# A change to a kernel

A Trainium2 kernel in Tile for eight cores. Each change is traced through the code before it is run; then its result is given, and at the end why.

## The inputs

From the reference program:

~~~python
kernel_name = 'mk_flamingo_gated_d1_seqx_r4_1186a5'
~~~

The reference program's inputs, by name, type and shape, before any split over the cores:

~~~text
x: bfloat16 [32, 256, 256]
ctx_2048: bfloat16 [32, 77, 512]
g_xattn: bfloat16 [1]
g_ffn: bfloat16 [1]
L0_xattn_Wq: bfloat16 [256, 1024]
L0_xattn_Wkv: bfloat16 [512, 2048]
L0_xattn_null_kv: bfloat16 [2, 64]
L0_xattn_Wout: bfloat16 [1024, 256]
L0_xattn_ln_scale: bfloat16 [256]
L0_xattn_ln_bias: bfloat16 [256]
L0_ffn_Wr: bfloat16 [256, 32]
L0_ffn_br: bfloat16 [32]
L0_ffn_Wg_s: bfloat16 [256, 128]
L0_ffn_bg_s: bfloat16 [128]
L0_ffn_Wu_s: bfloat16 [256, 128]
L0_ffn_bu_s: bfloat16 [128]
L0_ffn_Wd_s: bfloat16 [128, 256]
L0_ffn_bd_s: bfloat16 [256]
L0_ffn_Wg: bfloat16 [32, 256, 128]
L0_ffn_bg: bfloat16 [32, 128]
L0_ffn_Wu: bfloat16 [32, 256, 128]
L0_ffn_bu: bfloat16 [32, 128]
L0_ffn_Wd: bfloat16 [32, 128, 256]
L0_ffn_bd: bfloat16 [32, 256]
~~~

## The kernel

This version passes the check below.

~~~python
import concourse.bass as bass
import concourse.tile as tile
from concourse import mybir
from concourse.kernels.custom_comms.mesh import tile_mesh_allgather_device
BF = mybir.dt.bfloat16
F32 = mybir.dt.float32
ALU = mybir.AluOpType
ACTF = mybir.ActivationFunctionType
AX = mybir.AxisListType
def input_shard_spec():
    ax = ("core_a", "core_b", "hbm")
    return {"x": (ax, None, None), "ctx_2048": (ax, None, None)}
def kernel(tc, ins, outs):
    nc = tc.nc
    ins = {k: v[tuple(slice(None) for _ in v.shape)] for k, v in ins.items()}
    out = outs[0][:, :, :]
    NB, J = 4, 78
    with (
        tc.sbuf_pool(name="per", bufs=1) as per,
        tc.sbuf_pool(name="rot", bufs=2) as rot,
        tc.psum_pool(name="ps", bufs=1) as ps,
        tc.tile_pool(name="dr", bufs=1, space=bass.MemoryType.DRAM) as dr,
    ):
        NBUF = {"w": 3, "a": 2, "x": 1, "y0": 1, "y1": 1}
        rings = {"w": [0, ["w"]], "a": [0, ["a", "y0", "a", "y1", "x"]]}
        marks = set()
        def P(ring, shape, dt, name):
            r = rings[ring]
            tag = r[1][r[0] % len(r[1])]
            r[0] += 1
            return ps.tile(shape, dt, tag=tag, bufs=NBUF[tag], name=name)
        def W(shape, dt=F32, name="w"):
            return P("w", shape, dt, name)
        def A(shape, dt=F32, name="a"):
            return P("a", shape, dt, name)
        cx = per.tile([77, 4, 512], BF, tag="cx", name="cx")
        cv = ins["ctx_2048"].rearrange("b m c -> m b c")
        nc.sync.dma_start(out=cx[:, :, 0:256], in_=cv[:, :, 0:256])
        nc.sync.dma_start(out=cx[:, :, 256:512], in_=cv[:, :, 256:512])
        nkt = per.tile([128, 1], BF, name="nkt")
        nkd = ins["L0_xattn_null_kv"].rearrange("t (d o) -> t d o", o=1)
        nc.scalar.dma_start(out=nkt[0:64, :], in_=nkd[0])
        nc.scalar.dma_start(out=nkt[64:128, :], in_=nkd[0])
        xs = per.tile([128, 8, 256], BF, name="xs")
        xv = ins["x"].rearrange("b (s p) d -> p (b s) d", p=128)
        wkv = per.tile([128, 4, 2048], BF, tag="wkv", name="wkv")
        wkv_d = ins["L0_xattn_Wkv"].rearrange("(k p) f -> p k f", p=128)
        nc.sync.dma_start(out=wkv[:, :, 0:256], in_=wkv_d[:, :, 0:256])
        nc.sync.dma_start(out=xs[:, 0:2], in_=xv[:, 0:2])
        nc.sync.dma_start(out=wkv[:, :, 256:512], in_=wkv_d[:, :, 256:512])
        nc.sync.dma_start(out=wkv[:, :, 512:1024], in_=wkv_d[:, :, 512:1024])
        wq = per.tile([128, 2, 1024], BF, name="wq")
        nc.sync.dma_start(out=wq[:], in_=ins["L0_xattn_Wq"].rearrange("(k p) f -> p k f", p=128))
        V = per.tile([J, NB, 16, 65], BF, name="V")
        nc.gpsimd.memset(V[:, :, :, 64:65], 1.0)
        nvd = ins["L0_xattn_null_kv"][1:2, :].unsqueeze(1).to_broadcast([1, 64, 64])
        nc.sync.dma_start(out=wkv[:, :, 1024:1536], in_=wkv_d[:, :, 1024:1536])
        nc.sync.dma_start(out=wkv[:, :, 1536:2048], in_=wkv_d[:, :, 1536:2048])
        nc.sync.dma_start(out=V[77:78, :, :, 0:64].rearrange("p b h d -> p (b h) d"), in_=nvd)
        nc.sync.dma_start(out=xs[:, 2:8], in_=xv[:, 2:8])
        wo = per.tile([128, 8, 256], BF, name="wo")
        nc.sync.dma_start(out=wo[:], in_=ins["L0_xattn_Wout"].rearrange("(k p) f -> p k f", p=128))
        gg = per.tile([128, 2], BF, name="gg")
        nc.sync.dma_start(out=gg[:, 0:1], in_=ins["g_xattn"].unsqueeze(0).to_broadcast([128, 1]))
        nc.sync.dma_start(out=gg[:, 1:2], in_=ins["g_ffn"].unsqueeze(0).to_broadcast([128, 1]))
        lsb = per.tile([128, 2, 256], BF, name="lsb")
        nc.sync.dma_start(out=lsb[:, 0, :], in_=ins["L0_xattn_ln_scale"].unsqueeze(0).to_broadcast([128, 256]))
        nc.sync.dma_start(out=lsb[:, 1, :], in_=ins["L0_xattn_ln_bias"].unsqueeze(0).to_broadcast([128, 256]))
        brb = per.tile([128, 32], BF, name="brb")
        nc.sync.dma_start(out=brb[:], in_=ins["L0_ffn_br"].unsqueeze(0).to_broadcast([128, 32]))
        wr = per.tile([128, 2, 32], BF, name="wr")
        nc.sync.dma_start(out=wr[:], in_=ins["L0_ffn_Wr"].rearrange("(p k) e -> p k e", k=2))
        bias_n = per.tile([66, 128], BF, name="bias_n")
        nc.sync.dma_start(out=bias_n[0:32, :], in_=ins["L0_ffn_bg"])
        nc.sync.dma_start(out=bias_n[32:33, :], in_=ins["L0_ffn_bg_s"].unsqueeze(0))
        nc.sync.dma_start(out=bias_n[33:65, :], in_=ins["L0_ffn_bu"])
        nc.sync.dma_start(out=bias_n[65:66, :], in_=ins["L0_ffn_bu_s"].unsqueeze(0))
        wg = per.tile([128, 33, 2, 128], BF, name="wg")
        wu = per.tile([128, 33, 2, 128], BF, name="wu")
        wd = per.tile([128, 33, 256], BF, name="wd")
        nc.sync.dma_start(out=wg[:, 32], in_=ins["L0_ffn_Wg_s"].rearrange("(p k) i -> p k i", k=2))
        nc.sync.dma_start(out=wu[:, 32], in_=ins["L0_ffn_Wu_s"].rearrange("(p k) i -> p k i", k=2))
        nc.sync.dma_start(out=wd[:, 32], in_=ins["L0_ffn_Wd_s"])
        bda = per.tile([33, 256], BF, name="bda")
        nc.sync.dma_start(out=bda[0:32, :], in_=ins["L0_ffn_bd"])
        nc.sync.dma_start(out=bda[32:33, :], in_=ins["L0_ffn_bd_s"].unsqueeze(0))
        for s in range(0, 32, 8):
            nc.sync.dma_start(out=wg[:, s:s + 8], in_=ins["L0_ffn_Wg"][s:s + 8].rearrange("e (p k) i -> p e k i", k=2))
            nc.sync.dma_start(out=wu[:, s:s + 8], in_=ins["L0_ffn_Wu"][s:s + 8].rearrange("e (p k) i -> p e k i", k=2))
            nc.sync.dma_start(out=wd[:, s:s + 8], in_=ins["L0_ffn_Wd"][s:s + 8].rearrange("e i h -> i e h"))
        zero = per.tile([128, 512], BF, name="zero")
        nc.vector.memset(zero[:], 0.0)
        warm = W([128, 512], name="warm")
        for _ in range(8):
            nc.tensor.matmul(warm[:], lhsT=zero[:, 0:128], rhs=zero[:], start=True, stop=True)
        ident = per.tile([128, 128], BF, name="ident")
        nc.vector.memset(ident[:], 0.0)
        nc.gpsimd.affine_select(out=ident[:], in_=ident[:], compare_op=ALU.not_equal, fill=1.0,
                                base=0, pattern=[[-1, 128]], channel_multiplier=1)
        mhalf = per.tile([128, 2], F32, name="mhalf")
        nc.vector.memset(mhalf[:], -0.5)
        wT = per.tile([33, 1024], BF, name="wT")
        wdram = dr.tile([32, 1024], BF, name="wdram")
        xnT = per.tile([128, 2, 1024], BF, name="xnT")
        x1 = per.tile([128, 8, 256], F32, name="x1")
        cT = per.tile([128, 4, NB * 77], BF, name="cT")
        kT = per.tile([128, 8, NB, J], BF, name="kT")
        sel = per.tile([128, 8, J], BF, name="sel")
        mwide = per.tile([128, 8, 128], BF, name="mwide")
        bgu = per.tile([128, 66], F32, name="bgu")
        bgh = per.tile([128, 33], F32, name="bgh")
        tg = per.tile([128, 2], F32, name="tg")
        ls2 = per.tile([128, 256], F32, name="ls2")
        lb2 = per.tile([128, 256], F32, name="lb2")
        nc.vector.memset(sel[:], 0.0)
        nc.vector.memset(mwide[:], 0.0)
        nc.vector.memset(wT[32:33, :], 1.0)
        def const1():
            for base in (0, -64):
                nc.gpsimd.affine_select(out=sel[:], in_=sel[:], compare_op=ALU.not_equal, fill=-1.0,
                                        base=base, pattern=[[-1, 8], [0, J]], channel_multiplier=1)
        def const2():
            nc.scalar.activation(out=tg[:], in_=gg[:], func=ACTF.Tanh)
            nc.vector.tensor_scalar(out=ls2[:], in0=lsb[:, 0, :], scalar1=tg[:, 0:1], scalar2=None, op0=ALU.mult)
            nc.vector.tensor_scalar(out=lb2[:], in0=lsb[:, 1, :], scalar1=tg[:, 0:1], scalar2=None, op0=ALU.mult)
        def biasT():
            pb = A([128, 66], BF, name="pb")
            nc.tensor.transpose(out=pb[:], in_=bias_n[:], identity=ident[0:66, 0:66])
            nc.vector.tensor_copy(out=bgu[:], in_=pb[:])
            nc.vector.tensor_scalar(out=bgh[:], in0=pb[:, 0:33], scalar1=0.5, scalar2=None, op0=ALU.mult)
        pows = [None]
        def ln_stats(src, n, eps, tag):
            st = rot.tile([128, n, 6], F32, tag=tag + "st", name="st")
            mv = rot.tile([128, n, 2], F32, tag=tag + "mv", name="mv", bufs=4)
            rs = rot.tile([128, n], F32, tag=tag + "rs", name="rs", bufs=4)
            for i, s in enumerate(src):
                nc.vector.bn_stats(out=st[:, i, :], in_=s)
                nc.vector.bn_aggr(out=mv[:, i, :], in_=st[:, i, :])
            nc.gpsimd.tensor_scalar(out=rs[:], in0=mv[:, :, 1], scalar1=float(eps), scalar2=None, op0=ALU.add)
            pows[0] = nc.gpsimd.tensor_tensor(out=rs[:], in0=rs[:], in1=mhalf[:, 0:n], op=ALU.pow)
            return mv, rs
        def ln1_stats(b):
            mv, rs = ln_stats([xs[:, 2 * b + i, :] for i in range(2)], 2, 1e-5, "l1")
            xn = rot.tile([128, 2, 256], BF, tag="xn", name="xn")
            for i in range(2):
                nc.vector.tensor_scalar(out=xn[:, i, :], in0=xs[:, 2 * b + i, :], scalar1=mv[:, i, 0:1],
                                        scalar2=rs[:, i:i + 1], op0=ALU.subtract, op1=ALU.mult)
            xns[b] = xn
        xns = {}
        def ln1(b):
            xn = xns[b]
            pt = A([128, 2, 256], BF, name="pt")
            for i in range(2):
                for k in range(2):
                    nc.tensor.transpose(out=pt[:, k, i * 128:(i + 1) * 128], in_=xn[:, i, k * 128:(k + 1) * 128],
                                        identity=ident[:])
            nc.vector.tensor_copy(out=xnT[:, :, b * 256:(b + 1) * 256], in_=pt[:])
        def ctxT():
            nc.vector.tensor_copy(out=kT[:, :, :, 77], in_=nkt[:].unsqueeze(2).to_broadcast([128, 8, NB]))
            for kk in range(2):
                pc = W([128, 2, NB, 78], BF, name="pc")
                for k in range(2):
                    for b in range(NB):
                        c0 = (2 * kk + k) * 128
                        nc.tensor.transpose(out=pc[:, k, b, 0:77], in_=cx[:, b, c0:c0 + 128], identity=ident[0:77, 0:77])
                nc.scalar.copy(out=cT[:, 2 * kk:2 * kk + 2].rearrange("p k (b j) -> p (k b) j", j=77),
                               in_=pc[:, :, :, 0:77].rearrange("p k b j -> p (k b) j"))
        def kproj(m):
            pk = W([128, NB, 77], name="pk")
            for k in range(4):
                mm = nc.tensor.matmul(pk[:].rearrange("p b j -> p (b j)"), lhsT=wkv[:, k, m * 128:(m + 1) * 128],
                                 rhs=cT[:, k], start=k == 0, stop=k == 3)
            nc.scalar.copy(out=kT[:, m, :, 0:77], in_=pk[:])
            return mm
        def vproj0(hh):
            pv = W([77, 512], name="pv")
            for k in range(4):
                nc.tensor.matmul(pv[:], lhsT=cT[:, k, 0:77], rhs=wkv[:, k, 1024 + hh * 512:1024 + (hh + 1) * 512],
                                 start=k == 0, stop=k == 3)
            nc.scalar.copy(out=V[0:77, 0, hh * 8:(hh + 1) * 8, 0:64], in_=pv[:].rearrange("p (h d) -> p h d", h=8))
        def vproj(c, hh):
            r0, nr = c * 128, (128, 103)[c]
            pv = W([128, 512], name="pv")
            for k in range(4):
                nc.tensor.matmul(pv[0:nr, :], lhsT=cT[:, k, 77 + r0:77 + r0 + nr],
                                 rhs=wkv[:, k, 1024 + hh * 512:1024 + (hh + 1) * 512], start=k == 0, stop=k == 3)
            vs = rot.tile([128, 512], BF, tag="vs", name="vs")
            nc.scalar.copy(out=vs[0:nr, :], in_=pv[0:nr, :])
            for b in range(1, 4):
                lo, hi = max(r0, (b - 1) * 77), min(r0 + nr, b * 77)
                if lo < hi:
                    nc.sync.dma_start(out=V[lo - (b - 1) * 77:hi - (b - 1) * 77, b, hh * 8:(hh + 1) * 8, 0:64],
                                      in_=vs[lo - r0:hi - r0, :].rearrange("p (h d) -> p h d", h=8))
        qTs = {}
        def qproj(b, j):
            if j == 0:
                qTs[b] = rot.tile([128, 8, 256], BF, tag="qT", name="qT", bufs=3)
            pq = A([128, 2, 256], name="pq")
            for i in range(2):
                m = 2 * j + i
                for k in range(2):
                    nc.tensor.matmul(pq[:, i, :], lhsT=wq[:, k, m * 128:(m + 1) * 128],
                                     rhs=xnT[:, k, b * 256:(b + 1) * 256], start=k == 0, stop=k == 1)
            nc.scalar.mul(out=qTs[b][:, 2 * j:2 * j + 2, :], in_=pq[:], mul=0.125)
        def attn(b):
            for j in range(4):
                qproj(b, j)
                yield
            qT = qTs[b]
            mT = rot.tile([128, 256], BF, tag="mT", name="mT")
            for tt in range(2):
                t = 2 * b + tt
                for q in range(2):
                    ss = [A([128, 4, J], name="s%d" % o) for o in range(2)]
                    for i in range(4):
                        p = 4 * q + i
                        for o in range(2):
                            nc.tensor.matmul(ss[o][:, i, :], lhsT=qT[64 * o:64 * o + 64, p, tt * 128:(tt + 1) * 128],
                                             rhs=kT[64 * o:64 * o + 64, p, b, :], start=True, stop=True)
                    for o in range(2):
                        nc.vector.reduce_max(out=mwide[:, t, 64 * o + 4 * q:64 * o + 4 * q + 4], in_=ss[o][:], axis=AX.X)
                    yield
            pm = A([128, 256], BF, name="pm")
            for tt in range(2):
                nc.tensor.transpose(out=pm[:, tt * 128:(tt + 1) * 128], in_=mwide[:, 2 * b + tt, :], identity=ident[:])
            nc.vector.tensor_copy(out=mT[:], in_=pm[:])
            yield
            eT = rot.tile([J, 8, 2, 256], BF, tag="eT", name="eT")
            for q in range(4):
                ss = [A([J, 512], name="sT%d" % o) for o in range(2)]
                for i in range(2):
                    p = 2 * q + i
                    for o in range(2):
                        nc.tensor.matmul(ss[o][:, i * 256:(i + 1) * 256], lhsT=kT[64 * o:64 * o + 64, p, b, :],
                                         rhs=qT[64 * o:64 * o + 64, p, :], start=True, stop=False)
                    for o in range(2):
                        nc.tensor.matmul(ss[o][:, i * 256:(i + 1) * 256], lhsT=sel[64 * o:64 * o + 64, p, :],
                                         rhs=mT[64 * o:64 * o + 64, :], start=False, stop=True)
                for o in range(2):
                    act_chain(nc.scalar.activation, out=eT[:, 2 * q:2 * q + 2, o, :],
                              in_=ss[o][:].rearrange("p (i t) -> p i t", i=2), func=ACTF.Exp)
            marks.add(b)
            yield
            obs = []
            with tc.issue_after(pows[0].ins):
                for t in (2 * b, 2 * b + 1):
                    nc.gpsimd.tensor_tensor(out=x1[:, t, :], in0=xs[:, t, :], in1=lb2[:], op=ALU.add)
            for tt in range(2):
                ob = rot.tile([128, 16, 64], BF, tag="ob", name="ob")
                obs.append(ob)
                for h0, g in ((0, 6), (6, 6), (12, 4)):
                    po = A([128, g, 65], name="po")
                    for i in range(g):
                        h = h0 + i
                        nc.tensor.matmul(po[:, i, :], lhsT=eT[:, h // 2, h % 2, tt * 128:(tt + 1) * 128],
                                         rhs=V[:, b, h, :], start=True, stop=True)
                    rr = rot.tile([128, g], F32, tag="rr%d" % g, name="rr")
                    nc.vector.reciprocal(out=rr[:], in_=po[:, :, 64])
                    nc.vector.tensor_tensor(out=ob[:, h0:h0 + g, :], in0=po[:, :, 0:64],
                                            in1=rr[:].unsqueeze(2).to_broadcast([128, g, 64]), op=ALU.mult)
                    yield
            oTs = []
            for tt in range(2):
                pt = A([128, 8, 128], BF, name="pt2")
                obf = obs[tt][:].rearrange("p h d -> p (h d)")
                for k in range(8):
                    nc.tensor.transpose(out=pt[:, k, :], in_=obf[:, k * 128:(k + 1) * 128], identity=ident[:])
                oT = rot.tile([128, 8, 128], BF, tag="oT", name="oT")
                nc.scalar.copy(out=oT[:], in_=pt[:])
                oTs.append(oT)
                yield
            x2 = rot.tile([128, 2, 256], BF, tag="x2", name="x2")
            for tt in range(2):
                t = 2 * b + tt
                px = A([128, 256], name="px")
                for k in range(8):
                    nc.tensor.matmul(px[:], lhsT=oTs[tt][:, k, :], rhs=wo[:, k, :], start=k == 0, stop=k == 7)
                mv, rs = ln_stats([px[:]], 1, 1e-6, "lo")
                tmp = rot.tile([128, 256], F32, tag="tmp", name="tmp")
                nc.vector.scalar_tensor_tensor(out=tmp[:], in0=px[:], scalar=mv[:, 0, 0:1], in1=ls2[:],
                                               op0=ALU.subtract, op1=ALU.mult)
                nc.vector.scalar_tensor_tensor(out=x1[:, t, :], in0=tmp[:], scalar=rs[:, 0:1], in1=x1[:, t, :],
                                               op0=ALU.mult, op1=ALU.add)
                yield
            mv, rs = ln_stats([x1[:, 2 * b + i, :] for i in range(2)], 2, 1e-5, "l2")
            for tt in range(2):
                t = 2 * b + tt
                nc.vector.tensor_scalar(out=x2[:, tt, :], in0=x1[:, t, :], scalar1=mv[:, tt, 0:1], scalar2=rs[:, tt:tt + 1],
                                        op0=ALU.subtract, op1=ALU.mult)
            yield
            p2 = A([128, 2, 256], BF, name="p2")
            for tt in range(2):
                for k in range(2):
                    nc.tensor.transpose(out=p2[:, k, tt * 128:(tt + 1) * 128], in_=x2[:, tt, k::2], identity=ident[:])
            nc.vector.tensor_copy(out=x2T[:, :, b * 256:(b + 1) * 256], in_=p2[:])
            yield
            pl = A([128, 2, 32], name="pl")
            for tt in range(2):
                t = 2 * b + tt
                for k in range(2):
                    nc.tensor.matmul(pl[:, tt, :], lhsT=x2T[:, k, t * 128:(t + 1) * 128], rhs=wr[:, k, :],
                                     start=k == 0, stop=k == 1)
            lg = rot.tile([128, 2, 32], F32, tag="lg", name="lg")
            nc.vector.tensor_tensor(out=lg[:], in0=pl[:], in1=brb[:].unsqueeze(1).to_broadcast([128, 2, 32]), op=ALU.add)
            af = rot.tile([128, 2, 32], F32, tag="af", name="af")
            nc.scalar.activation(out=lg[:], in_=lg[:], func=ACTF.Tanh, scale=0.5)
            nc.vector.tensor_scalar(out=af[:], in0=lg[:], scalar1=0.5, scalar2=0.5, op0=ALU.mult, op1=ALU.add)
            m8 = rot.tile([128, 2, 8], F32, tag="m8", name="m8")
            rp = rot.tile([128, 2, 32], F32, tag="rp", name="rp")
            sm = rot.tile([128, 2], F32, tag="sm", name="sm")
            for tt in range(2):
                nc.vector.max(out=m8[:, tt, :], in_=af[:, tt, :])
                nc.vector.match_replace(out=rp[:, tt, :], in_to_replace=m8[:, tt, :], in_values=af[:, tt, :], imm_value=0.0)
            nc.vector.reduce_sum(out=sm[:], in_=m8[:], axis=AX.X)
            nc.vector.tensor_scalar(out=sm[:], in0=sm[:], scalar1=1e-9, scalar2=None, op0=ALU.add)
            nc.vector.reciprocal(out=sm[:], in_=sm[:])
            nc.vector.tensor_tensor(out=af[:], in0=af[:], in1=rp[:], op=ALU.subtract)
            wb = rot.tile([128, 2, 32], BF, tag="wb", name="wb")
            nc.vector.tensor_tensor(out=wb[:], in0=af[:], in1=sm[:].unsqueeze(2).to_broadcast([128, 2, 32]), op=ALU.mult)
            yield
            pw = A([32, 256], BF, name="pw")
            for tt in range(2):
                nc.tensor.transpose(out=pw[:, tt * 128:(tt + 1) * 128], in_=wb[:, tt, :], identity=ident[:])
            nc.vector.tensor_copy(out=wT[0:32, b * 256:(b + 1) * 256], in_=pw[:])
            nc.sync.dma_start(out=wdram[:, b * 256:(b + 1) * 256], in_=wT[0:32, b * 256:(b + 1) * 256])
            yield
        last_act = [None]
        def act_chain(f, **kw):
            if last_act[0] is None:
                r = f(**kw)
            else:
                with tc.issue_after(last_act[0]):
                    r = f(**kw)
            last_act[0] = r.ins
        def ffn(b0, nb):
            T, t0, nt = nb * 256, b0 * 256, nb * 2
            ys = [ps.tile([128, 2, 256], F32, tag="y%d" % i, bufs=1, name="y%d" % i) for i in range(nb)]
            order = [32] + list(range(32))
            def down(e, h, first):
                for t in range(nt):
                    nc.tensor.matmul(ys[t // 2][:, t % 2, :], lhsT=h[:, t * 128:(t + 1) * 128], rhs=wd[:, e, :],
                                     start=first and t % 2 == 0, stop=False, skip_group_check=True)
            pend = []
            for n, e in enumerate(order):
                if e < 32 and e % 4 == 0:
                    wbc = rot.tile([128, 4, 512], BF, tag="wbc", name="wbc", bufs=4)
                    nc.sync.dma_start(out=wbc[:, :, 0:T],
                                      in_=wdram[e:e + 4, t0:t0 + T].unsqueeze(0).to_broadcast([128, 4, T]))
                if nb == 1:
                    gu = W([128, 2, 256], name="gu")
                    g, u = gu[:, 0, :], gu[:, 1, :]
                else:
                    g, u = W([128, 512], name="g")[:], W([128, 512], name="u")[:]
                for w_, p_ in ((wg, g), (wu, u)):
                    for k in range(2):
                        nc.tensor.matmul(p_, lhsT=w_[:, e, k, :], rhs=x2T[:, k, t0:t0 + T],
                                         start=k == 0, stop=k == 1)
                gb = rot.tile([128, 512], BF, tag="gb", name="gb", bufs=3)
                h1 = rot.tile([128, 512], BF, tag="h1", name="h1", bufs=4)
                act_chain(nc.scalar.activation, out=gb[:, 0:T], in_=g, func=ACTF.Silu, bias=bgu[:, e:e + 1])
                nc.vector.scalar_tensor_tensor(out=h1[:, 0:T], in0=u, scalar=bgu[:, 33 + e:34 + e], in1=gb[:, 0:T],
                                               op0=ALU.add, op1=ALU.mult)
                if e < 32:
                    h = rot.tile([128, 512], BF, tag="h", name="h", bufs=5)
                    eng = nc.gpsimd if n % 2 == 0 else nc.vector
                    eng.tensor_tensor(out=h[:, 0:T], in0=h1[:, 0:T], in1=wbc[:, e % 4, 0:T], op=ALU.mult)
                else:
                    h = h1
                pend.append((e, h, n == 0))
                if len(pend) > 3:
                    down(*pend.pop(0))
                yield
            for q in pend:
                down(*q)
            for t in range(nt):
                nc.tensor.matmul(ys[t // 2][:, t % 2, :], lhsT=wT[:, t0 + t * 128:t0 + (t + 1) * 128],
                                 rhs=bda[:], start=False, stop=t % 2 == 1, skip_group_check=True)
            of = rot.tile([128, 4, 256], BF, tag="of", name="of")
            for t in range(nt):
                nc.vector.scalar_tensor_tensor(out=of[:, t, :], in0=ys[t // 2][:, t % 2, :], scalar=tg[:, 1:2],
                                               in1=x1[:, 2 * b0 + t, :], op0=ALU.mult, op1=ALU.add)
            ev = per.tile([128, 8, nt * 256], BF, tag="wkv", name="ev")
            tile_mesh_allgather_device(tc, ev[:], of[:, 0:nt].rearrange("p t d -> p (t d)"), "R P F -> S P R F",
                                       replica_groups=[list(range(8))])
            ov = out.rearrange("(r c) (s p) d -> r p c s d", r=8, p=128)
            for r in range(8):
                nc.sync.dma_start(out=ov[r, :, b0:b0 + nb].rearrange("p c s d -> p (c s) d"),
                                  in_=ev[:, r].rearrange("p (t d) -> p t d", t=nt))
            yield
        def ffn_last(b):
            t0 = b * 256
            ys = [ps.tile([128, 256], F32, tag="y%d" % i, bufs=1, name="yl%d" % i) for i in range(2)]
            hs = rot.tile([128, 256], BF, tag="hs", name="hs", bufs=1)
            hk = [rot.tile([128, 16, 256], BF, tag="eT", name="hk") for _ in range(2)]
            order = [32] + list(range(32))
            def hsel(e):
                return hs[:] if e == 32 else hk[e // 16][:, e % 16, :]
            def down(e, t):
                nc.tensor.matmul(ys[t][:], lhsT=hsel(e)[:, t * 128:(t + 1) * 128], rhs=wd[:, e, :],
                                 start=e == 32, stop=False)
            def finish(t):
                nc.tensor.matmul(ys[t][:], lhsT=wT[:, t0 + t * 128:t0 + (t + 1) * 128], rhs=bda[:], start=False, stop=True)
                of = rot.tile([128, 256], BF, tag="ofl", name="ofl")
                nc.vector.scalar_tensor_tensor(out=of[:], in0=ys[t][:], scalar=tg[:, 1:2], in1=x1[:, 2 * b + t, :],
                                               op0=ALU.mult, op1=ALU.add)
                ev = rot.tile([128, 8, 256], BF, tag="qT", name="evl", bufs=3)
                tile_mesh_allgather_device(tc, ev[:], of[:], "R P F -> S P R F", replica_groups=[list(range(8))])
                ov = out.rearrange("(r c) (s p) d -> c s p r d", r=8, p=128)
                for r in range(0, 8, 2):
                    nc.sync.dma_start(out=ov[b, t, :, r:r + 2], in_=ev[:, r:r + 2])
            pend = []
            for n, e in enumerate(order):
                if e < 32 and e % 4 == 0:
                    wbc = rot.tile([128, 4, 512], BF, tag="wbc", name="wbc", bufs=4)
                    nc.sync.dma_start(out=wbc[:, :, 0:256],
                                      in_=wdram[e:e + 4, t0:t0 + 256].unsqueeze(0).to_broadcast([128, 4, 256]))
                gu = W([128, 2, 256], name="gu")
                for i, w_ in enumerate((wg, wu)):
                    for k in range(2):
                        nc.tensor.matmul(gu[:, i, :], lhsT=w_[:, e, k, :], rhs=x2T[:, k, t0:t0 + 256],
                                         start=k == 0, stop=k == 1)
                gb = rot.tile([128, 512], BF, tag="gb", name="gb", bufs=3)
                act_chain(nc.scalar.activation, out=gb[:, 0:256], in_=gu[:, 0, :], func=ACTF.Silu, bias=bgu[:, e:e + 1])
                h1 = hs if e == 32 else rot.tile([128, 512], BF, tag="h1", name="h1", bufs=4)
                nc.vector.scalar_tensor_tensor(out=h1[:, 0:256], in0=gu[:, 1, :], scalar=bgu[:, 33 + e:34 + e],
                                               in1=gb[:, 0:256], op0=ALU.add, op1=ALU.mult)
                if e < 32:
                    eng = nc.gpsimd if e % 2 == 1 and e < 30 else nc.vector
                    eng.tensor_tensor(out=hsel(e), in0=h1[:, 0:256], in1=wbc[:, e % 4, 0:256], op=ALU.mult)
                pend.append(e)
                if len(pend) > 4:
                    down(pend.pop(0), 0)
                yield
            for e in pend:
                down(e, 0)
            finish(0)
            yield
            for e in order:
                down(e, 1)
            finish(1)
            yield
        def seq(*gens):
            for g in gens:
                yield from g
        def call(f, *a):
            f(*a)
            yield
        def merge(a, b, na, nb_):
            live = [a, b]
            while live:
                for g, n in ((a, na), (b, nb_)):
                    if g in live:
                        for _ in range(n):
                            if next(g, "end") == "end":
                                live.remove(g)
                                break
        def hp(g, off):
            while True:
                with tc.high_priority(off):
                    if next(g, "end") == "end":
                        return
                yield
        def zipped(a, b, na, nb_):
            while True:
                for _ in range(na):
                    if next(a, "end") == "end":
                        return
                take(b, nb_)
        def take(g, n):
            for _ in range(n):
                if next(g, "end") == "end":
                    return
        ctxT()
        kproj(0)
        kproj(1)
        ln1_stats(0)
        const1()
        for m in range(2, 8):
            mm = kproj(m)
            if m == 5:
                with tc.issue_after(mm.ins):
                    ln1(0)
        x2T = per.tile([128, 2, 1024], BF, tag="cx", name="x2T")
        a0, a1, a2, a3 = attn(0), attn(1), attn(2), attn(3)
        fill = seq(call(vproj0, 0), call(ln1_stats, 1), call(vproj0, 1), call(const2), call(ln1, 1), call(vproj, 0, 0),
                   call(ln1_stats, 2), call(vproj, 0, 1), call(ln1, 2), call(biasT), call(ln1_stats, 3),
                   call(vproj, 1, 0), call(vproj, 1, 1), call(ln1, 3))
        take(a0, 4)
        r1 = seq(fill, a1)
        zipped(hp(a0, 150), r1, 1, 1)
        while 1 not in marks:
            take(r1, 1)
        rings["a"] = [0, ["a", "a", "x"]]
        rings["w"] = [0, ["w", "w", "w", "y1"]]
        merge(ffn(0, 1), hp(seq(r1, a2), 150), 3, 4)
        rings["a"] = [0, ["a"]]
        rings["w"] = [0, ["w", "w", "w", "x"]]
        f12 = ffn(1, 2)
        zipped(hp(a3, 150), f12, 1, 1)
        take(f12, 99)
        rings["w"] = [0, ["w", "a", "w", "x", "a", "w"]]
        take(ffn_last(3), 99)
~~~

## The check

Each version is built for the chip and then run in the instruction-level simulator with its race detector on. The run must end, and the outputs must be finite and agree with the reference within bounds. A version can fail by a data race, a semaphore race, a deadlock, NaN or inf, wrong values, a read of memory that it has not written, or a refusal by the build. The simulator fills memory that was never written with NaN and refuses most reads of bytes that still belong to an earlier tile. Tile gives a tile its slot at its first write; tiles of one tag take their slots in the order in which the code first writes them, while other ready work may be reordered; a deadlock over slots is found when the kernel is built.

## Change 1, to the kernel above

~~~diff
--- before.py
+++ after.py
@@ -21,6 +21,15 @@
         tc.psum_pool(name="ps", bufs=1) as ps,
         tc.tile_pool(name="dr", bufs=1, space=bass.MemoryType.DRAM) as dr,
     ):
+        pel = [None]
+        def MM(*a, **k):
+            r = nc.tensor.matmul(*a, **k)
+            pel[0] = r.ins
+            return r
+        def TR(**k):
+            r = nc.tensor.transpose(**k)
+            pel[0] = r.ins
+            return r
         NBUF = {"w": 3, "a": 2, "x": 1, "y0": 1, "y1": 1}
         rings = {"w": [0, ["w"]], "a": [0, ["a", "y0", "a", "y1", "x"]]}
         marks = set()
@@ -92,7 +101,7 @@
         nc.vector.memset(zero[:], 0.0)
         warm = W([128, 512], name="warm")
         for _ in range(8):
-            nc.tensor.matmul(warm[:], lhsT=zero[:, 0:128], rhs=zero[:], start=True, stop=True)
+            MM(warm[:], lhsT=zero[:, 0:128], rhs=zero[:], start=True, stop=True)
         ident = per.tile([128, 128], BF, name="ident")
         nc.vector.memset(ident[:], 0.0)
         nc.gpsimd.affine_select(out=ident[:], in_=ident[:], compare_op=ALU.not_equal, fill=1.0,
@@ -125,7 +134,7 @@
             nc.vector.tensor_scalar(out=lb2[:], in0=lsb[:, 1, :], scalar1=tg[:, 0:1], scalar2=None, op0=ALU.mult)
         def biasT():
             pb = A([128, 66], BF, name="pb")
-            nc.tensor.transpose(out=pb[:], in_=bias_n[:], identity=ident[0:66, 0:66])
+            TR(out=pb[:], in_=bias_n[:], identity=ident[0:66, 0:66])
             nc.vector.tensor_copy(out=bgu[:], in_=pb[:])
             nc.vector.tensor_scalar(out=bgh[:], in0=pb[:, 0:33], scalar1=0.5, scalar2=None, op0=ALU.mult)
         pows = [None]
@@ -152,7 +161,7 @@
             pt = A([128, 2, 256], BF, name="pt")
             for i in range(2):
                 for k in range(2):
-                    nc.tensor.transpose(out=pt[:, k, i * 128:(i + 1) * 128], in_=xn[:, i, k * 128:(k + 1) * 128],
+                    TR(out=pt[:, k, i * 128:(i + 1) * 128], in_=xn[:, i, k * 128:(k + 1) * 128],
                                         identity=ident[:])
             nc.vector.tensor_copy(out=xnT[:, :, b * 256:(b + 1) * 256], in_=pt[:])
         def ctxT():
@@ -162,27 +171,27 @@
                 for k in range(2):
                     for b in range(NB):
                         c0 = (2 * kk + k) * 128
-                        nc.tensor.transpose(out=pc[:, k, b, 0:77], in_=cx[:, b, c0:c0 + 128], identity=ident[0:77, 0:77])
+                        TR(out=pc[:, k, b, 0:77], in_=cx[:, b, c0:c0 + 128], identity=ident[0:77, 0:77])
                 nc.scalar.copy(out=cT[:, 2 * kk:2 * kk + 2].rearrange("p k (b j) -> p (k b) j", j=77),
                                in_=pc[:, :, :, 0:77].rearrange("p k b j -> p (k b) j"))
         def kproj(m):
             pk = W([128, NB, 77], name="pk")
             for k in range(4):
-                mm = nc.tensor.matmul(pk[:].rearrange("p b j -> p (b j)"), lhsT=wkv[:, k, m * 128:(m + 1) * 128],
+                mm = MM(pk[:].rearrange("p b j -> p (b j)"), lhsT=wkv[:, k, m * 128:(m + 1) * 128],
                                  rhs=cT[:, k], start=k == 0, stop=k == 3)
             nc.scalar.copy(out=kT[:, m, :, 0:77], in_=pk[:])
             return mm
         def vproj0(hh):
             pv = W([77, 512], name="pv")
             for k in range(4):
-                nc.tensor.matmul(pv[:], lhsT=cT[:, k, 0:77], rhs=wkv[:, k, 1024 + hh * 512:1024 + (hh + 1) * 512],
+                MM(pv[:], lhsT=cT[:, k, 0:77], rhs=wkv[:, k, 1024 + hh * 512:1024 + (hh + 1) * 512],
                                  start=k == 0, stop=k == 3)
             nc.scalar.copy(out=V[0:77, 0, hh * 8:(hh + 1) * 8, 0:64], in_=pv[:].rearrange("p (h d) -> p h d", h=8))
         def vproj(c, hh):
             r0, nr = c * 128, (128, 103)[c]
             pv = W([128, 512], name="pv")
             for k in range(4):
-                nc.tensor.matmul(pv[0:nr, :], lhsT=cT[:, k, 77 + r0:77 + r0 + nr],
+                MM(pv[0:nr, :], lhsT=cT[:, k, 77 + r0:77 + r0 + nr],
                                  rhs=wkv[:, k, 1024 + hh * 512:1024 + (hh + 1) * 512], start=k == 0, stop=k == 3)
             vs = rot.tile([128, 512], BF, tag="vs", name="vs")
             nc.scalar.copy(out=vs[0:nr, :], in_=pv[0:nr, :])
@@ -199,7 +208,7 @@
             for i in range(2):
                 m = 2 * j + i
                 for k in range(2):
-                    nc.tensor.matmul(pq[:, i, :], lhsT=wq[:, k, m * 128:(m + 1) * 128],
+                    MM(pq[:, i, :], lhsT=wq[:, k, m * 128:(m + 1) * 128],
                                      rhs=xnT[:, k, b * 256:(b + 1) * 256], start=k == 0, stop=k == 1)
             nc.scalar.mul(out=qTs[b][:, 2 * j:2 * j + 2, :], in_=pq[:], mul=0.125)
         def attn(b):
@@ -215,14 +224,15 @@
                     for i in range(4):
                         p = 4 * q + i
                         for o in range(2):
-                            nc.tensor.matmul(ss[o][:, i, :], lhsT=qT[64 * o:64 * o + 64, p, tt * 128:(tt + 1) * 128],
+                            MM(ss[o][:, i, :], lhsT=qT[64 * o:64 * o + 64, p, tt * 128:(tt + 1) * 128],
                                              rhs=kT[64 * o:64 * o + 64, p, b, :], start=True, stop=True)
                     for o in range(2):
                         nc.vector.reduce_max(out=mwide[:, t, 64 * o + 4 * q:64 * o + 4 * q + 4], in_=ss[o][:], axis=AX.X)
                     yield
             pm = A([128, 256], BF, name="pm")
-            for tt in range(2):
-                nc.tensor.transpose(out=pm[:, tt * 128:(tt + 1) * 128], in_=mwide[:, 2 * b + tt, :], identity=ident[:])
+            with tc.issue_after(pel[0]):
+                for tt in range(2):
+                    TR(out=pm[:, tt * 128:(tt + 1) * 128], in_=mwide[:, 2 * b + tt, :], identity=ident[:])
             nc.vector.tensor_copy(out=mT[:], in_=pm[:])
             yield
             eT = rot.tile([J, 8, 2, 256], BF, tag="eT", name="eT")
@@ -231,10 +241,10 @@
                 for i in range(2):
                     p = 2 * q + i
                     for o in range(2):
-                        nc.tensor.matmul(ss[o][:, i * 256:(i + 1) * 256], lhsT=kT[64 * o:64 * o + 64, p, b, :],
+                        MM(ss[o][:, i * 256:(i + 1) * 256], lhsT=kT[64 * o:64 * o + 64, p, b, :],
                                          rhs=qT[64 * o:64 * o + 64, p, :], start=True, stop=False)
                     for o in range(2):
-                        nc.tensor.matmul(ss[o][:, i * 256:(i + 1) * 256], lhsT=sel[64 * o:64 * o + 64, p, :],
+                        MM(ss[o][:, i * 256:(i + 1) * 256], lhsT=sel[64 * o:64 * o + 64, p, :],
                                          rhs=mT[64 * o:64 * o + 64, :], start=False, stop=True)
                 for o in range(2):
                     act_chain(nc.scalar.activation, out=eT[:, 2 * q:2 * q + 2, o, :],
@@ -252,7 +262,7 @@
                     po = A([128, g, 65], name="po")
                     for i in range(g):
                         h = h0 + i
-                        nc.tensor.matmul(po[:, i, :], lhsT=eT[:, h // 2, h % 2, tt * 128:(tt + 1) * 128],
+                        MM(po[:, i, :], lhsT=eT[:, h // 2, h % 2, tt * 128:(tt + 1) * 128],
                                          rhs=V[:, b, h, :], start=True, stop=True)
                     rr = rot.tile([128, g], F32, tag="rr%d" % g, name="rr")
                     nc.vector.reciprocal(out=rr[:], in_=po[:, :, 64])
@@ -264,7 +274,7 @@
                 pt = A([128, 8, 128], BF, name="pt2")
                 obf = obs[tt][:].rearrange("p h d -> p (h d)")
                 for k in range(8):
-                    nc.tensor.transpose(out=pt[:, k, :], in_=obf[:, k * 128:(k + 1) * 128], identity=ident[:])
+                    TR(out=pt[:, k, :], in_=obf[:, k * 128:(k + 1) * 128], identity=ident[:])
                 oT = rot.tile([128, 8, 128], BF, tag="oT", name="oT")
                 nc.scalar.copy(out=oT[:], in_=pt[:])
                 oTs.append(oT)
@@ -274,7 +284,7 @@
                 t = 2 * b + tt
                 px = A([128, 256], name="px")
                 for k in range(8):
-                    nc.tensor.matmul(px[:], lhsT=oTs[tt][:, k, :], rhs=wo[:, k, :], start=k == 0, stop=k == 7)
+                    MM(px[:], lhsT=oTs[tt][:, k, :], rhs=wo[:, k, :], start=k == 0, stop=k == 7)
                 mv, rs = ln_stats([px[:]], 1, 1e-6, "lo")
                 tmp = rot.tile([128, 256], F32, tag="tmp", name="tmp")
                 nc.vector.scalar_tensor_tensor(out=tmp[:], in0=px[:], scalar=mv[:, 0, 0:1], in1=ls2[:],
@@ -289,17 +299,19 @@
                                         op0=ALU.subtract, op1=ALU.mult)
             yield
             p2 = A([128, 2, 256], BF, name="p2")
-            for tt in range(2):
-                for k in range(2):
-                    nc.tensor.transpose(out=p2[:, k, tt * 128:(tt + 1) * 128], in_=x2[:, tt, k::2], identity=ident[:])
+            with tc.issue_after(pel[0]):
+                for tt in range(2):
+                    for k in range(2):
+                        TR(out=p2[:, k, tt * 128:(tt + 1) * 128], in_=x2[:, tt, k::2], identity=ident[:])
             nc.vector.tensor_copy(out=x2T[:, :, b * 256:(b + 1) * 256], in_=p2[:])
             yield
             pl = A([128, 2, 32], name="pl")
-            for tt in range(2):
-                t = 2 * b + tt
-                for k in range(2):
-                    nc.tensor.matmul(pl[:, tt, :], lhsT=x2T[:, k, t * 128:(t + 1) * 128], rhs=wr[:, k, :],
-                                     start=k == 0, stop=k == 1)
+            with tc.issue_after(pel[0]):
+                for tt in range(2):
+                    t = 2 * b + tt
+                    for k in range(2):
+                        MM(pl[:, tt, :], lhsT=x2T[:, k, t * 128:(t + 1) * 128], rhs=wr[:, k, :],
+                                         start=k == 0, stop=k == 1)
             lg = rot.tile([128, 2, 32], F32, tag="lg", name="lg")
             nc.vector.tensor_tensor(out=lg[:], in0=pl[:], in1=brb[:].unsqueeze(1).to_broadcast([128, 2, 32]), op=ALU.add)
             af = rot.tile([128, 2, 32], F32, tag="af", name="af")
@@ -319,8 +331,9 @@
             nc.vector.tensor_tensor(out=wb[:], in0=af[:], in1=sm[:].unsqueeze(2).to_broadcast([128, 2, 32]), op=ALU.mult)
             yield
             pw = A([32, 256], BF, name="pw")
-            for tt in range(2):
-                nc.tensor.transpose(out=pw[:, tt * 128:(tt + 1) * 128], in_=wb[:, tt, :], identity=ident[:])
+            with tc.issue_after(pel[0]):
+                for tt in range(2):
+                    TR(out=pw[:, tt * 128:(tt + 1) * 128], in_=wb[:, tt, :], identity=ident[:])
             nc.vector.tensor_copy(out=wT[0:32, b * 256:(b + 1) * 256], in_=pw[:])
             nc.sync.dma_start(out=wdram[:, b * 256:(b + 1) * 256], in_=wT[0:32, b * 256:(b + 1) * 256])
             yield
@@ -338,7 +351,7 @@
             order = [32] + list(range(32))
             def down(e, h, first):
                 for t in range(nt):
-                    nc.tensor.matmul(ys[t // 2][:, t % 2, :], lhsT=h[:, t * 128:(t + 1) * 128], rhs=wd[:, e, :],
+                    MM(ys[t // 2][:, t % 2, :], lhsT=h[:, t * 128:(t + 1) * 128], rhs=wd[:, e, :],
                                      start=first and t % 2 == 0, stop=False, skip_group_check=True)
             pend = []
             for n, e in enumerate(order):
@@ -353,7 +366,7 @@
                     g, u = W([128, 512], name="g")[:], W([128, 512], name="u")[:]
                 for w_, p_ in ((wg, g), (wu, u)):
                     for k in range(2):
-                        nc.tensor.matmul(p_, lhsT=w_[:, e, k, :], rhs=x2T[:, k, t0:t0 + T],
+                        MM(p_, lhsT=w_[:, e, k, :], rhs=x2T[:, k, t0:t0 + T],
                                          start=k == 0, stop=k == 1)
                 gb = rot.tile([128, 512], BF, tag="gb", name="gb", bufs=3)
                 h1 = rot.tile([128, 512], BF, tag="h1", name="h1", bufs=4)
@@ -373,7 +386,7 @@
             for q in pend:
                 down(*q)
             for t in range(nt):
-                nc.tensor.matmul(ys[t // 2][:, t % 2, :], lhsT=wT[:, t0 + t * 128:t0 + (t + 1) * 128],
+                MM(ys[t // 2][:, t % 2, :], lhsT=wT[:, t0 + t * 128:t0 + (t + 1) * 128],
                                  rhs=bda[:], start=False, stop=t % 2 == 1, skip_group_check=True)
             of = rot.tile([128, 4, 256], BF, tag="of", name="of")
             for t in range(nt):
@@ -396,10 +409,10 @@
             def hsel(e):
                 return hs[:] if e == 32 else hk[e // 16][:, e % 16, :]
             def down(e, t):
-                nc.tensor.matmul(ys[t][:], lhsT=hsel(e)[:, t * 128:(t + 1) * 128], rhs=wd[:, e, :],
+                MM(ys[t][:], lhsT=hsel(e)[:, t * 128:(t + 1) * 128], rhs=wd[:, e, :],
                                  start=e == 32, stop=False)
             def finish(t):
-                nc.tensor.matmul(ys[t][:], lhsT=wT[:, t0 + t * 128:t0 + (t + 1) * 128], rhs=bda[:], start=False, stop=True)
+                MM(ys[t][:], lhsT=wT[:, t0 + t * 128:t0 + (t + 1) * 128], rhs=bda[:], start=False, stop=True)
                 of = rot.tile([128, 256], BF, tag="ofl", name="ofl")
                 nc.vector.scalar_tensor_tensor(out=of[:], in0=ys[t][:], scalar=tg[:, 1:2], in1=x1[:, 2 * b + t, :],
                                                op0=ALU.mult, op1=ALU.add)
@@ -417,7 +430,7 @@
                 gu = W([128, 2, 256], name="gu")
                 for i, w_ in enumerate((wg, wu)):
                     for k in range(2):
-                        nc.tensor.matmul(gu[:, i, :], lhsT=w_[:, e, k, :], rhs=x2T[:, k, t0:t0 + 256],
+                        MM(gu[:, i, :], lhsT=w_[:, e, k, :], rhs=x2T[:, k, t0:t0 + 256],
                                          start=k == 0, stop=k == 1)
                 gb = rot.tile([128, 512], BF, tag="gb", name="gb", bufs=3)
                 act_chain(nc.scalar.activation, out=gb[:, 0:256], in_=gu[:, 0, :], func=ACTF.Silu, bias=bgu[:, e:e + 1])
@@ -482,14 +495,32 @@
                     ln1(0)
         x2T = per.tile([128, 2, 1024], BF, tag="cx", name="x2T")
         a0, a1, a2, a3 = attn(0), attn(1), attn(2), attn(3)
-        fill = seq(call(vproj0, 0), call(ln1_stats, 1), call(vproj0, 1), call(const2), call(ln1, 1), call(vproj, 0, 0),
-                   call(ln1_stats, 2), call(vproj, 0, 1), call(ln1, 2), call(biasT), call(ln1_stats, 3),
-                   call(vproj, 1, 0), call(vproj, 1, 1), call(ln1, 3))
         take(a0, 4)
-        r1 = seq(fill, a1)
-        zipped(hp(a0, 150), r1, 1, 1)
+        h0, h1 = hp(a0, 150), a1
+        fill = [call(vproj0, 0), call(vproj0, 1), call(ln1_stats, 1), call(ln1, 1), call(vproj, 0, 0),
+                call(vproj, 0, 1), call(const2)]
+        for f in fill:
+            take(h0, 1)
+            take(f, 1)
+        for _ in range(4):
+            take(h0, 1)
+            take(h1, 1)
+        take(call(biasT), 1)
+        for _ in range(4):
+            take(h0, 1)
+            take(h1, 1)
+        take(call(vproj, 1, 0), 1)
+        take(h0, 1)
+        take(h1, 1)
+        take(call(vproj, 1, 1), 1)
+        r1 = seq(h1, call(ln1_stats, 2), call(ln1, 2), call(ln1_stats, 3), call(ln1, 3))
         while 1 not in marks:
             take(r1, 1)
+        take(h0, 1)
+        take(r1, 1)
+        take(h0, 1)
+        take(r1, 1)
+        take(h0, 9)
         rings["a"] = [0, ["a", "a", "x"]]
         rings["w"] = [0, ["w", "w", "w", "y1"]]
         merge(ffn(0, 1), hp(seq(r1, a2), 150), 3, 4)
~~~

### Trace

1. The hunks, in order.
   - `MM` and `TR` wrap matmul and transpose, and store the last PE instruction in `pel[0]`. No buffer changes.
   - Warm-up, `biasT`, `ln1`, `ctxT`, `kproj`, `vproj0`, `vproj`, `qproj`, the scores, `eT`, `po`, `pt2`, `px`, `down`, the gate/up matmuls and `finish`: calls renamed to the wrappers, with the same operands.
   - `pm`, `p2`, `pl` and `pw`: the PE instructions are placed under `tc.issue_after(pel[0])`. PSUM ring `a`.
   - Driver: `fill` becomes a list in a new order, `h0` and `h1` are stepped by hand, and stats/`ln1` of batches 2 and 3 move behind `a1`. This touches the trace order of `V`, `xnT`, `lb2`, `ls2`, `tg`, `bgu`, `xns` and the PSUM rings.

2. The wrappers. `MM(*a, **k)` forwards positional and keyword arguments. `TR(**k)` takes keywords only, and every `TR(` call passes `out=`, `in_=`, `identity=`. `kproj` still returns `mm` with `.ins`, because `MM` returns `r`. `pel` is defined before the first `MM(warm[:], ...)`. Names closed.

3. Can the added `issue_after(pel[0])` edges close a cycle? The argument is evaluated on entry, so it names a PE instruction traced earlier, and every edge runs from older to younger. At the first `pm` it is the last score matmul or a `vproj` matmul traced just before. That instruction needs a `w` or `a` slot whose earlier holders were also traced earlier, and their readers do not depend on the new `pm`. Tags are granted in code order as well. No backward edge is visible.

4. Count the yields of `attn(b)`: four for `qproj`, four for the scores (two `tt` by two `q`), one for `pm`, one for `eT` with `marks.add(b)`, six for `po` (two by three), two for `pt2`, two for `px`, one for `x2`, one for `p2`, one for `wb`, one for `pw`. The total is 24. `take(a0, 4)` consumes the four `qproj` yields, leaving 20. `hp` advances the inner generator by one per `next`, so `take(h0, 1)` is exactly one inner step.

5. Run the new fill loop, `take(h0, 1)` and then `take(f, 1)`.
   - Trip 1: `h0` traces scores tt=0,q=0; then `vproj0(0)`.
   - Trip 2: scores tt=0,q=1; then `vproj0(1)`.
   - Trip 3: scores tt=1,q=0; then `ln1_stats(1)`.
   - Trip 4: scores tt=1,q=1; then `ln1(1)`.
   - Trip 5: `pm`; then `vproj(0, 0)`.
   - Trip 6: `eT`, mark 0; then `vproj(0, 1)`.
   - Trip 7: the step after the `eT` yield up to the first `po` yield; then `const2`.

6. What does trip 7's `h0` step read? Its `po` reads `V[:, 0, h, :]` for heads 0 to 5. Those bytes come from `vproj0(0)` in trip 1, the ones column from the memset, and partition 77 from the `nvd` DMA, all traced earlier. `V` closes.

7. The same step begins, before any `po`, with `nc.gpsimd.tensor_tensor(out=x1[:, t, :], in0=xs[:, t, :], in1=lb2[:], op=ALU.add)` for t = 0 and 1. Who wrote `lb2` by then? The only writer is in `const2`: `nc.vector.tensor_scalar(out=lb2[:], in0=lsb[:, 1, :], scalar1=tg[:, 0:1], ...)`. No memset covers `lb2`; the memsets are on `zero`, `ident`, `mhalf`, `V`'s ones, `sel`, `mwide` and `wT[32:33]`. `const2` is the seventh entry of `fill`, and its `take(f, 1)` comes after the seventh `take(h0, 1)`.

8. Is the count off by one, so that `const2` comes first? After `take(a0, 4)` the generator rests at the yield for j=3. The next four steps are the scores, the fifth is `pm`, the sixth `eT`, and the seventh resumes after `marks.add(b)`. `call(f, *a)` runs `f` only at its first `next`, so building the list does not run `const2` early. The count stands.

9. Could the framework order the read behind the later write? Dependencies follow trace order through access history, so the read of `lb2` at trip 7 has no earlier writer, and `const2`'s write becomes a write-after-read. The write cannot supply the read on any schedule. `issue_after(pows[0].ins)` only ties the add to the last pow on GpSimd, which is `ln1_stats(1)`'s, and it carries no tie to `const2`. Before the change `const2` was the fourth fill entry, reached after four `a0` steps and three before this read, so the order there was sound.

10. What the read meets: `lb2` is a fresh 128 x 256 fp32 tile in the pool `per`, with its own tag and one slot, given at its first write. At the read it has no written bytes. The result would enter `x1` for t = 0 and 1 as NaN if the read were let through, but the fault is met first at the read itself.

11. The other moved reads. `ls2` and `tg` are first used at `px`, step 15 of `h0`, after trip 7: closed. `qproj(1)` reads `xnT` of batch 1, filled in trip 4, and `h1` starts after the loop: closed. `bgu` comes from `biasT`, before `ffn(0, 1)`. V of batch 1 needs context columns 77 to 153, which is rows 0 to 76 of `c=0`: closed by trips 5 and 6. `xnT` of batches 2 and 3 is written inside `r1`, and `seq(r1, a2)` keeps it ahead of `a2`. `h0` gets 7+4+4+1 = 16 steps before the mark loop, then 2 and up to 9, so it finishes its 20 and `x2T` and `wdram` of batch 0 precede `ffn(0, 1)`.

12. Weighing: the wrappers, the edges and the other moves close. The read of `lb2` ahead of its only writer is certain on every schedule and is met early. A refused read of an unwritten tile is the expected form, with NaN reaching `x1` as the lesser possibility. The forecast is a failure by a read of memory never written.

Verdict before the run: it reads memory that it has not written, or goes out of bounds (chance of passing: 3 in 100).

### Result

The version read memory that it had not written, or went out of bounds.

~~~text
concourse.bass_interp.WorkerFailure: Worker process crashed during simulation: 1 (exit code 1), 2 (exit code 1), 3 (exit code 1), 4 (exit code 1), 5 (exit code 1), 6 (exit code 1), 7 (exit code 1), 8 (exit code 1)
Worker 1 raised RuntimeError: Attempt to read data for sbuf tensor lb2_193 (id: 36) accessed memory that's uninitialized
(The other workers' errors are in this exception's `raised`, and on stderr.)
~~~

## Trying a fix

Steps 7 and 8 found this fault: `lb2_193` in the message is the tile `lb2`, read by the `x1` add in the seventh `take(h0, 1)` before `call(const2)`, seventh in `fill`, writes it. All eight workers crash alike; worker 1's error names the tensor. Putting `const2` sixth supplies the write.

~~~diff
--- before.py
+++ after.py
@@ -499,5 +499,5 @@
         h0, h1 = hp(a0, 150), a1
         fill = [call(vproj0, 0), call(vproj0, 1), call(ln1_stats, 1), call(ln1, 1), call(vproj, 0, 0),
-                call(vproj, 0, 1), call(const2)]
+                call(const2), call(vproj, 0, 1)]
         for f in fill:
             take(h0, 1)
~~~

Trip 6 now traces `const2` after the `eT` step, so `lb2`, `ls2` and `tg` are written before trip 7 adds `lb2`. `vproj(0, 1)` moves to trip 7, still long before the first `po` of batch 1 reads `V`. Batch 0 needs only `vproj0`. Slot counts and step counts stay the same: 16 steps of `h0`, then 2 and up to 9. A second fault hidden by the early crash, such as a deadlock or a race, is the remaining risk and looks small. Chance of passing: 90 in 100.

The patched version passed the check.

The passing run confirms that `const2` in sixth place closes the refused read; the patched version was not run on a chip. The patch cures the fault and keeps the change, giving up only one trip's earliness of `vproj(0, 1)`. The code shows no second place to mend.

## Why change 1 failed

The rule is Tile's: dependencies follow the traced accesses, so a write traced after a read can only wait for that read. The passing kernel was protected because `const2` was its fourth filler, traced three `a0` steps before the add. A chip would be harmed (not run): the add would take whatever bytes lie there into `x1`, which feeds the output.

The trace in hindsight. The forecast of the failure was right. Steps 7 and 8 decided it.

Step 3 is false in "the last score matmul or a `vproj` matmul traced just before". At the first `pm` (trip 5) the last wrapped PE instruction is `ln1(1)`'s final transpose, traced at the end of trip 4. The edge still runs from older to younger.

Step 11 is false in "`ls2` and `tg` are first used at `px`". That holds for `ls2`, read just after the `px` matmuls, but `tg` is first read inside `const2` itself and later by `ffn`, not at `px`. Neither slip touches the finding.

The result settles step 12's doubt: the read was refused, not carried on as NaN.

To carry over. When interleaved generators are re-sequenced by hand in Tile, count each generator's steps to every first read of a constant and confirm that the call writing it is traced earlier; a writer traced later in the same trip is too late.
